# Chunk schedule of the GAT edge pass among the expert units, and pacing of its row gathers on the Pool queue

A Trainium2 kernel in raw Bass, reviewed for correctness before it was run.

## The reference

~~~python
import numpy as np
import jax
import jax.numpy as jnp
def _softmax(x, axis=-1):
    return jax.nn.softmax(x, axis=axis)
def _gelu(x):
    return jax.nn.gelu(x, approximate=True)
def _silu(x):
    return jax.nn.silu(x)
def _sigmoid(x):
    return jax.nn.sigmoid(x)
def _layernorm(x, axis=-1, eps=1e-05):
    m = jnp.mean(x, axis=axis, keepdims=True)
    v = jnp.var(x, axis=axis, keepdims=True)
    return (x - m) / jnp.sqrt(v + eps)
def _scatter_add(tgt, idx, src, axis=0):
    return tgt.at[idx].add(src)
def _segment_sum(src, seg, n):
    return jax.ops.segment_sum(src, seg, n)
kernel_name = 'mk_gps_d1_gnn_r8_853ba5'
def setup_inputs(seed: int=0):
    np.random.seed(seed)
    _w = jnp.asarray
    def _rec_inputs():
        import jax
        import jax.numpy as jnp
        _gk = jax.random.key(seed)
        x = -0.0003713 + 1 * jax.random.normal(jax.random.fold_in(_gk, 1), (12500, 256), jnp.float32)
        src = jax.random.randint(jax.random.fold_in(_gk, 2), (200000,), 0, 12500, jnp.int32)
        dst = jax.random.randint(jax.random.fold_in(_gk, 3), (200000,), 0, 12500, jnp.int32)
        _o = jnp.argsort(dst, stable=True)
        src = src[_o]
        dst = dst[_o]
        return (x, src, dst)
    x, src, dst = _rec_inputs()
    def _L0_gnn_setup():
        import jax, jax.numpy as jnp
        import numpy as np
        N_NODES = 6250
        N_EDGES = 100000
        D_IN = 256
        D_OUT = 256
        BN_EPS = 1e-05
        def _forward(x, edge_index, w1, b1, gamma, beta, w2, b2, w_gcn, b_gcn):
            n = x.shape[0]
            h = x @ w1.T + b1
            mean = jnp.mean(h, axis=0)
            var = jnp.var(h, axis=0)
            h = (h - mean) * jax.lax.rsqrt(var + BN_EPS) * gamma + beta
            h = jax.nn.relu(h)
            h = h @ w2.T + b2
            xw = h @ w_gcn.T
            src = jnp.concatenate([edge_index[0], jnp.arange(n, dtype=edge_index.dtype)])
            dst = jnp.concatenate([edge_index[1], jnp.arange(n, dtype=edge_index.dtype)])
            deg = jax.ops.segment_sum(jnp.ones_like(dst, dtype=xw.dtype), dst, num_segments=n)
            dinv = jnp.where(deg > 0, jax.lax.rsqrt(jnp.maximum(deg, 1.0)), 0.0)
            norm = dinv[src] * dinv[dst]
            msgs = xw[src] * norm[:, None]
            out = jax.ops.segment_sum(msgs, dst, num_segments=n) + b_gcn
            return out
        key = jax.random.key(seed)
        ks = jax.random.split(key, 8)
        x = jax.random.normal(ks[0], (N_NODES, D_IN), dtype=jnp.float32)
        edge_index = jax.random.randint(ks[1], (2, N_EDGES), 0, N_NODES, dtype=jnp.int64)
        s1 = 1.0 / np.sqrt(D_IN)
        s2 = 1.0 / np.sqrt(D_OUT)
        w1 = jax.random.uniform(ks[2], (D_OUT, D_IN), jnp.float32, -s1, s1)
        b1 = jax.random.uniform(ks[3], (D_OUT,), jnp.float32, -s1, s1)
        gamma = jnp.ones((D_OUT,), jnp.float32)
        beta = jnp.zeros((D_OUT,), jnp.float32)
        w2 = jax.random.uniform(ks[4], (D_OUT, D_OUT), jnp.float32, -s2, s2)
        b2 = jax.random.uniform(ks[5], (D_OUT,), jnp.float32, -s2, s2)
        w_gcn = jax.random.uniform(ks[6], (D_OUT, D_OUT), jnp.float32, -s2, s2)
        b_gcn = jnp.zeros((D_OUT,), jnp.float32)
        return {'x': x, 'edge_index': edge_index, 'w1': w1, 'b1': b1, 'gamma': gamma, 'beta': beta, 'w2': w2, 'b2': b2, 'w_gcn': w_gcn, 'b_gcn': b_gcn}
    _L0_gnn_all = _L0_gnn_setup()
    _L0_gnn_in = {k: v for k, v in _L0_gnn_all.items() if k in ('w1', 'b1', 'gamma', 'beta', 'w2', 'b2', 'w_gcn', 'b_gcn')}
    del _L0_gnn_all
    def _L0_mix_setup():
        import jax, jax.numpy as jnp
        import numpy as np
        D_MODEL = 256
        NUM_HEADS = 8
        DEPTH = D_MODEL // NUM_HEADS
        B, L = (32, 512)
        def _feature_map(x):
            return jax.nn.elu(x) + 1.0
        key = jax.random.key(seed)
        ks = jax.random.split(key, 9)
        sc = 1.0 / np.sqrt(D_MODEL)
        return {'x': jax.random.normal(ks[0], (B, L, D_MODEL), dtype=jnp.float32), 'wq': jax.random.normal(ks[1], (D_MODEL, D_MODEL), dtype=jnp.float32) * sc, 'bq': jnp.zeros((D_MODEL,), dtype=jnp.float32), 'wk': jax.random.normal(ks[2], (D_MODEL, D_MODEL), dtype=jnp.float32) * sc, 'bk': jnp.zeros((D_MODEL,), dtype=jnp.float32), 'wv': jax.random.normal(ks[3], (D_MODEL, D_MODEL), dtype=jnp.float32) * sc, 'bv': jnp.zeros((D_MODEL,), dtype=jnp.float32), 'wo': jax.random.normal(ks[4], (D_MODEL, D_MODEL), dtype=jnp.float32) * sc, 'bo': jnp.zeros((D_MODEL,), dtype=jnp.float32)}
    _L0_mix_all = _L0_mix_setup()
    _L0_mix_in = {k: v for k, v in _L0_mix_all.items() if k in ('wq', 'bq', 'wk', 'bk', 'wv', 'bv', 'wo', 'bo')}
    del _L0_mix_all
    def _L0_ffn_setup():
        import jax, jax.numpy as jnp
        import numpy as np
        B, N, D = (16, 512, 256)
        NUM_EXPERTS, TOP_K, HEADS = (4, 2, 4)
        N_EDGES = 131072
        LN_EPS = 1e-05
        def _layernorm(x, g, b):
            mu = x.mean(-1, keepdims=True)
            var = ((x - mu) ** 2).mean(-1, keepdims=True)
            return (x - mu) * jax.lax.rsqrt(var + LN_EPS) * g + b
        def _forward(x, edge_index, W_gat, att_src, att_dst, b_gat, ln_gamma, ln_beta, W1, b1, W2, b2):
            Bc, Nc, Dc = x.shape
            M = Bc * Nc
            x_flat = x.reshape(M, Dc)
            h = (x_flat @ W_gat).reshape(M, HEADS, NUM_EXPERTS)
            loops = jnp.arange(M, dtype=edge_index.dtype)
            src = jnp.concatenate([edge_index[0], loops])
            dst = jnp.concatenate([edge_index[1], loops])
            a_src = (h * att_src).sum(-1)
            a_dst = (h * att_dst).sum(-1)
            e = jax.nn.leaky_relu(a_src[src] + a_dst[dst], negative_slope=0.2)
            e_max = jax.ops.segment_max(e, dst, num_segments=M)
            ee = jnp.exp(e - e_max[dst])
            denom = jax.ops.segment_sum(ee, dst, num_segments=M)
            alpha = ee / (denom[dst] + 1e-16)
            msg = h[src] * alpha[:, :, None]
            agg = jax.ops.segment_sum(msg, dst, num_segments=M).reshape(M, HEADS * NUM_EXPERTS) + b_gat
            scores = _layernorm(agg, ln_gamma, ln_beta).reshape(M, HEADS, NUM_EXPERTS).mean(1)
            scores = scores.reshape(Bc, Nc, NUM_EXPERTS)
            topk_s, topk_i = jax.lax.top_k(scores, TOP_K)
            w = jax.nn.softmax(topk_s, axis=-1)
            out = jnp.zeros_like(x)
            for ei in range(NUM_EXPERTS):
                g = jnp.where(topk_i == ei, w, 0.0).sum(-1)
                hh = jax.nn.gelu(x @ W1[ei] + b1[ei], approximate=False)
                out = out + g[..., None] * (hh @ W2[ei] + b2[ei])
            return out
        key = jax.random.key(seed)
        ks = jax.random.split(key, 8)
        s = 0.05
        return {'x': jax.random.normal(ks[0], (B, N, D), jnp.float32), 'W_gat': jax.random.normal(ks[1], (D, HEADS * NUM_EXPERTS), jnp.float32) * s, 'att_src': jax.random.normal(ks[2], (HEADS, NUM_EXPERTS), jnp.float32) * s, 'att_dst': jax.random.normal(ks[3], (HEADS, NUM_EXPERTS), jnp.float32) * s, 'b_gat': jnp.zeros((HEADS * NUM_EXPERTS,), jnp.float32), 'ln_gamma': jnp.ones((HEADS * NUM_EXPERTS,), jnp.float32), 'ln_beta': jnp.zeros((HEADS * NUM_EXPERTS,), jnp.float32), 'W1': jax.random.normal(ks[4], (NUM_EXPERTS, D, 2 * D), jnp.float32) * s, 'b1': jnp.zeros((NUM_EXPERTS, 2 * D), jnp.float32), 'W2': jax.random.normal(ks[5], (NUM_EXPERTS, 2 * D, D), jnp.float32) * s, 'b2': jnp.zeros((NUM_EXPERTS, D), jnp.float32), 'edge_index': jax.random.randint(ks[6], (2, N_EDGES), 0, B * N, jnp.int32)}
    _L0_ffn_all = _L0_ffn_setup()
    _L0_ffn_in = {k: v for k, v in _L0_ffn_all.items() if k in ('W_gat', 'att_src', 'att_dst', 'b_gat', 'ln_gamma', 'ln_beta', 'W1', 'b1', 'W2', 'b2', 'edge_index')}
    del _L0_ffn_all
    return {'x': x, 'src': src, 'dst': dst, 'L0_gnn_w1': _L0_gnn_in['w1'], 'L0_gnn_b1': _L0_gnn_in['b1'], 'L0_gnn_gamma': _L0_gnn_in['gamma'], 'L0_gnn_beta': _L0_gnn_in['beta'], 'L0_gnn_w2': _L0_gnn_in['w2'], 'L0_gnn_b2': _L0_gnn_in['b2'], 'L0_gnn_w_gcn': _L0_gnn_in['w_gcn'], 'L0_gnn_b_gcn': _L0_gnn_in['b_gcn'], 'L0_mix_wq': _L0_mix_in['wq'], 'L0_mix_bq': _L0_mix_in['bq'], 'L0_mix_wk': _L0_mix_in['wk'], 'L0_mix_bk': _L0_mix_in['bk'], 'L0_mix_wv': _L0_mix_in['wv'], 'L0_mix_bv': _L0_mix_in['bv'], 'L0_mix_wo': _L0_mix_in['wo'], 'L0_mix_bo': _L0_mix_in['bo'], 'L0_ffn_W_gat': _L0_ffn_in['W_gat'], 'L0_ffn_att_src': _L0_ffn_in['att_src'], 'L0_ffn_att_dst': _L0_ffn_in['att_dst'], 'L0_ffn_b_gat': _L0_ffn_in['b_gat'], 'L0_ffn_ln_gamma': _L0_ffn_in['ln_gamma'], 'L0_ffn_ln_beta': _L0_ffn_in['ln_beta'], 'L0_ffn_W1': _L0_ffn_in['W1'], 'L0_ffn_b1': _L0_ffn_in['b1'], 'L0_ffn_W2': _L0_ffn_in['W2'], 'L0_ffn_b2': _L0_ffn_in['b2'], 'L0_ffn_edge_index': _L0_ffn_in['edge_index']}
def reference(x, src, dst, L0_gnn_w1, L0_gnn_b1, L0_gnn_gamma, L0_gnn_beta, L0_gnn_w2, L0_gnn_b2, L0_gnn_w_gcn, L0_gnn_b_gcn, L0_mix_wq, L0_mix_bq, L0_mix_wk, L0_mix_bk, L0_mix_wv, L0_mix_bv, L0_mix_wo, L0_mix_bo, L0_ffn_W_gat, L0_ffn_att_src, L0_ffn_att_dst, L0_ffn_b_gat, L0_ffn_ln_gamma, L0_ffn_ln_beta, L0_ffn_W1, L0_ffn_b1, L0_ffn_W2, L0_ffn_b2, L0_ffn_edge_index):
    import jax
    import jax.numpy as jnp
    def _L0_gnn_ref(x, edge_index, w1, b1, gamma, beta, w2, b2, w_gcn, b_gcn):
        import jax, jax.numpy as jnp
        import numpy as np
        N_NODES = 6250
        N_EDGES = 100000
        D_IN = 256
        D_OUT = 256
        BN_EPS = 1e-05
        def _forward(x, edge_index, w1, b1, gamma, beta, w2, b2, w_gcn, b_gcn):
            n = x.shape[0]
            h = x @ w1.T + b1
            mean = jnp.mean(h, axis=0)
            var = jnp.var(h, axis=0)
            h = (h - mean) * jax.lax.rsqrt(var + BN_EPS) * gamma + beta
            h = jax.nn.relu(h)
            h = h @ w2.T + b2
            xw = h @ w_gcn.T
            src = jnp.concatenate([edge_index[0], jnp.arange(n, dtype=edge_index.dtype)])
            dst = jnp.concatenate([edge_index[1], jnp.arange(n, dtype=edge_index.dtype)])
            deg = jax.ops.segment_sum(jnp.ones_like(dst, dtype=xw.dtype), dst, num_segments=n)
            dinv = jnp.where(deg > 0, jax.lax.rsqrt(jnp.maximum(deg, 1.0)), 0.0)
            norm = dinv[src] * dinv[dst]
            msgs = xw[src] * norm[:, None]
            out = jax.ops.segment_sum(msgs, dst, num_segments=n) + b_gcn
            return out
        return _forward(x, edge_index, w1, b1, gamma, beta, w2, b2, w_gcn, b_gcn)
    def _L0_mix_ref(x, wq, bq, wk, bk, wv, bv, wo, bo):
        import jax, jax.numpy as jnp
        import numpy as np
        D_MODEL = 256
        NUM_HEADS = 8
        DEPTH = D_MODEL // NUM_HEADS
        B, L = (32, 512)
        def _feature_map(x):
            return jax.nn.elu(x) + 1.0
        b, l, _ = x.shape
        q = (x @ wq + bq).reshape(b, l, NUM_HEADS, DEPTH)
        k = (x @ wk + bk).reshape(b, l, NUM_HEADS, DEPTH)
        v = (x @ wv + bv).reshape(b, l, NUM_HEADS, DEPTH)
        q = _feature_map(q)
        k = _feature_map(k)
        kv = jnp.einsum('blhd,blhe->bhde', k, v)
        k_sum = jnp.sum(k, axis=1)
        qkv = jnp.einsum('blhd,bhde->blhe', q, kv)
        normalizer = jnp.einsum('blhd,bhd->blh', q, k_sum) + 1e-06
        out = qkv / normalizer[..., None]
        out = out.reshape(b, l, D_MODEL)
        return out @ wo + bo
    def _L0_ffn_ref(x, W_gat, att_src, att_dst, b_gat, ln_gamma, ln_beta, W1, b1, W2, b2, edge_index):
        import jax, jax.numpy as jnp
        import numpy as np
        B, N, D = (16, 512, 256)
        NUM_EXPERTS, TOP_K, HEADS = (4, 2, 4)
        N_EDGES = 131072
        LN_EPS = 1e-05
        def _layernorm(x, g, b):
            mu = x.mean(-1, keepdims=True)
            var = ((x - mu) ** 2).mean(-1, keepdims=True)
            return (x - mu) * jax.lax.rsqrt(var + LN_EPS) * g + b
        def _forward(x, edge_index, W_gat, att_src, att_dst, b_gat, ln_gamma, ln_beta, W1, b1, W2, b2):
            Bc, Nc, Dc = x.shape
            M = Bc * Nc
            x_flat = x.reshape(M, Dc)
            h = (x_flat @ W_gat).reshape(M, HEADS, NUM_EXPERTS)
            loops = jnp.arange(M, dtype=edge_index.dtype)
            src = jnp.concatenate([edge_index[0], loops])
            dst = jnp.concatenate([edge_index[1], loops])
            a_src = (h * att_src).sum(-1)
            a_dst = (h * att_dst).sum(-1)
            e = jax.nn.leaky_relu(a_src[src] + a_dst[dst], negative_slope=0.2)
            e_max = jax.ops.segment_max(e, dst, num_segments=M)
            ee = jnp.exp(e - e_max[dst])
            denom = jax.ops.segment_sum(ee, dst, num_segments=M)
            alpha = ee / (denom[dst] + 1e-16)
            msg = h[src] * alpha[:, :, None]
            agg = jax.ops.segment_sum(msg, dst, num_segments=M).reshape(M, HEADS * NUM_EXPERTS) + b_gat
            scores = _layernorm(agg, ln_gamma, ln_beta).reshape(M, HEADS, NUM_EXPERTS).mean(1)
            scores = scores.reshape(Bc, Nc, NUM_EXPERTS)
            topk_s, topk_i = jax.lax.top_k(scores, TOP_K)
            w = jax.nn.softmax(topk_s, axis=-1)
            out = jnp.zeros_like(x)
            for ei in range(NUM_EXPERTS):
                g = jnp.where(topk_i == ei, w, 0.0).sum(-1)
                hh = jax.nn.gelu(x @ W1[ei] + b1[ei], approximate=False)
                out = out + g[..., None] * (hh @ W2[ei] + b2[ei])
            return out
        return _forward(x, edge_index, W_gat, att_src, att_dst, b_gat, ln_gamma, ln_beta, W1, b1, W2, b2)
    edge_index = jnp.stack([src, dst])
    xn = _layernorm(x, axis=-1)
    x = x + _L0_gnn_ref(xn, edge_index, L0_gnn_w1, L0_gnn_b1, L0_gnn_gamma, L0_gnn_beta, L0_gnn_w2, L0_gnn_b2, L0_gnn_w_gcn, L0_gnn_b_gcn) + _L0_mix_ref(xn[None], L0_mix_wq, L0_mix_bq, L0_mix_wk, L0_mix_bk, L0_mix_wv, L0_mix_bv, L0_mix_wo, L0_mix_bo)[0]
    x = x + _L0_ffn_ref(_layernorm(x, axis=-1)[None], L0_ffn_W_gat, L0_ffn_att_src, L0_ffn_att_dst, L0_ffn_b_gat, L0_ffn_ln_gamma, L0_ffn_ln_beta, L0_ffn_W1, L0_ffn_b1, L0_ffn_W2, L0_ffn_b2, L0_ffn_edge_index)[0]
    return x
_drawn_inputs = setup_inputs
def setup_inputs(seed=0):
    import zlib
    import numpy as np
    out = dict(_drawn_inputs(seed))
    spreads = {'L0_gnn_gamma': (1.0, 0.2),
     'L0_gnn_beta': (0.0, 0.1),
     'L0_gnn_b_gcn': (0.0, 0.1),
     'L0_mix_bq': (0.0, 2.0),
     'L0_mix_bk': (0.0, 2.0),
     'L0_mix_bv': (0.0, 0.1),
     'L0_mix_bo': (0.0, 0.1),
     'L0_ffn_b_gat': (0.0, 0.1),
     'L0_ffn_ln_gamma': (1.0, 0.2),
     'L0_ffn_ln_beta': (0.0, 0.1),
     'L0_ffn_b1': (0.0, 0.1),
     'L0_ffn_b2': (0.0, 0.1)}
    factors = {'L0_gnn_b1': 64.0, 'L0_mix_wq': 11.285}
    for name, (base, spread) in spreads.items():
        noise = np.random.default_rng([zlib.crc32(name.encode()), seed]).standard_normal(out[name].shape)
        drawn = base * np.exp(spread * noise) if base else spread * noise
        out[name] = jnp.asarray(drawn.astype(out[name].dtype))
    for name, factor in factors.items():
        out[name] = (out[name] * factor).astype(out[name].dtype)
    return out
~~~

## The kernel before

This version passed the check below.

Parts that the change does not touch are left out, as marked.

~~~python
from contextlib import ExitStack, nullcontext
import concourse.bass as bass
from concourse import mybir
F32 = mybir.dt.float32
I32 = mybir.dt.int32
U32 = mybir.dt.uint32
U16 = mybir.dt.uint16
BF16 = mybir.dt.bfloat16
ALU = mybir.AluOpType
ACT = mybir.ActivationFunctionType
AX = mybir.AxisListType
N = 12500
D = 256
P = 128
TN = 125
NT = N // TN
SUB = 4
BN = SUB * TN
NB = N // BN
KC = D // P
HD = 32
EPS = 1e-5
E_GCN, GCN_P = 200000, 125
E_GAT, GAT_P = 131072, 128
GCN_C, GAT_C = E_GCN // GCN_P, E_GAT // GAT_P
BATCH = 8
HALVES = 2
ROUND = BATCH * HALVES
# ... lines 29 to 31 left out
UNIT_GCN = 1
S_GCN = steps_for(E_GCN, UNIT_GCN)
G_GCN = -(-S_GCN // P)
NE, FF = 4, 512
MC = FF // P
GH = 4
BIG = 1e30
GW = GH * NE
ROW = GW + GH
TROW = ROW + GH
TWIDE = 128
SELF = 1 << 14
HALF = E_GAT // P
GC = -(-(E_GAT + N) // P)
LIST = P * GC
LOW, TOP = 10, 17
EARLY = 21
HEAD = 2
# ... lines 50 to 55 left out
class Mem:
# ... lines 57 to 59 left out
    def clear(self):
# ... lines 61 to 67 left out
        for s in self.sems:
            self.nc.release_semaphore(s)
    def sb(self, name, shape, dt=F32):
        return self.ctx.enter_context(self.nc.sbuf_tensor(name, shape, dt))
    def ps(self, name, shape, dt=F32):
        return self.ctx.enter_context(self.nc.psum_tensor(name, shape, dt))
    def sem(self, name):
        self.sems.append(self.nc.alloc_semaphore(name))
        return self.sems[-1]
    def gather_sem(self, name):
        self.kept.append(self.nc.alloc_semaphore(name))
        return self.kept[-1]
    def dram(self, name, shape, dt=F32):
        return self.nc.dram_tensor(name, shape, dt).ap()
# ... lines 82 to 302 left out
def first_half(nc, K, A):
    HB = 16
# ... lines 305 to 511 left out
def table_rows(nc, K, A):
    with ExitStack() as ctx:
# ... lines 514 to 524 left out
        G = G_GCN
# ... lines 526 to 544 left out
        TABLE = 16 + G
# ... lines 546 to 548 left out
        with nc.Block() as block:
# ... lines 550 to 619 left out
            def _(dve):
# ... lines 621 to 657 left out
                ins = dve.tensor_scalar(first_i[:], first[:], float(E_GCN), None, ALU.min)
                assert n[0] == TABLE
                ins.then_inc(t_s, 1)
                dve.tensor_scalar(node0[:], tile[:], float(TN), None, ALU.mult).then_inc(t_s, 1)
# ... lines 662 to 688 left out
HIST = MIX2 + NB * W2 + 10
SLOTS = S_GCN // 2
def gather_mix(nc, K, A):
    RING, HB = 4, 16
    with ExitStack() as ctx:
# ... lines 694 to 697 left out
        hot_s, mm_s, add_s = (m.sem("g_" + s) for s in ("hot", "mm", "add"))
        got = [m.gather_sem(f"g_got{h}") for h in range(RING)]
        area = m.sb("m_area", [P, 9148])
        def part(at, size, shape=None, **kw):
# ... lines 702 to 748 left out
        X = [K.so_x[:, b] for b in range(2)]
# ... lines 750 to 765 left out
        sorted_out = side(TOP + 1, 0)
        assert sorted_out == 1
        flat = K.so_x[:].rearrange("p b c -> p (b c)")
        K.goes, K.opens, K.cut = (flat[:, 4 * HALF - (i + 1) * GC:4 * HALF - i * GC] for i in range(3))
        K.gat_src = own[:, 0:GC].bitcast(U32)
        with nc.Block() as block:
            @block.gpsimd
            def _(pool):
                pool.iota(loops, [[-1, HALF]], base=E_GAT - 1, channel_multiplier=-HALF).then_inc(made, 1)
                pool.iota(odd[:], [[1, 1]], base=0, channel_multiplier=1).then_inc(made, 1)
                for g in range(S_GCN // 4):
                    if g >= RING:
                        pool.wait_ge(mm_s, 2 * (g - RING + 1))
                    for j in range(4):
                        pool.indirect_dma_start(out=rows[:, g % RING, j], out_offset=None, in_=K.table,
                                                in_offset=bass.IndirectOffsetOnAxis(
                                                    ap=K.gcn_srcT[:, 4 * g + j:4 * g + j + 1], axis=0)
                                                ).then_inc(got[g % RING], 16)
            @block.sync
            def _(sp):
# ... lines 786 to 834 left out
            def _(pe):
                def gathered(p):
                    g, j = divmod(p, 2)
                    if j == 0:
                        pe.wait_ge(hot_s, g + 1)
                        pe.wait_ge(got[g % RING], 64 * (g // RING + 1))
                    if p >= 4:
                        pe.wait_ge(add_s, 2 * p - 6)
# ... lines 843 to 1085 left out
            def _(dve):
# ... lines 1087 to 1184 left out
                def sorter():
# ... lines 1186 to 1262 left out
                    for j in range(LOW - 1, -1, -1):
                        compare(X[b], X[1 - b], 1 << j, 2 * HALF)
                        b = 1 - b
                        yield
                    assert b == sorted_out and n[0] == merge0 + 36
                def lists():
                    nb = [0]
# ... lines 1270 to 1312 left out
                    add(p, tiles[p % 2 * 2:p % 2 * 2 + 2])
                    k, r = divmod(p - MIX1, W1)
                    if 0 <= k < NB:
                        if r in (1, 3):
                            q_sum(k, r // 2)
                        elif r in (4, 6, 8, 10):
                            k_sum(k, (r - 4) // 2)
                    middle(p - MIX1 - NB * W1)
                    k, r = divmod(p - MIX2, W2)
                    if 0 <= k < NB:
                        second(k, r)
                    numbers(p - HIST + 3)
                    if 0 <= p - HIST < half * W3:
                        degrees(p - HIST)
                    if p % 2 == 0:
                        next(order, None)
                    if p >= HIST - 40 and p % 2 == 1:
                        next(after, None)
                dve.wait_ge(used, half)
                dve.tensor_copy(by_tile[0:NT], pa[0:NT, q]).then_inc(last_s, 1)
                dve.wait_ge(lastp, 1)
                dve.tensor_copy(cnt2[q], pa[q, 0:NT]).then_inc(last_s, 1)
                dve.wait_ge(lastp, 3)
                dve.wait_ge(last_s, 2)
                dve.tensor_copy(tot[:], pb[:, 0:NT]).then_inc(last_s, 1)
                dve.tensor_tensor(upto[q], cnt2[q], pc[q, 0:NT], ALU.add).then_inc(last_s, 1)
                dve.wait_ge(last_s, 4)
                dve.tensor_tensor_scan(ends[:], tot[:], tot[:], 0.0, ALU.add, ALU.bypass).then_inc(last_s, 1)
                dve.wait_ge(last_s, 5)
                dve.tensor_tensor(ends[:], ends[:], tot[:], ALU.subtract).then_inc(last_s, 1)
                dve.wait_ge(last_s, 6)
                dve.tensor_tensor(upto[q], upto[q], ends[q], ALU.add).then_inc(last_s, 1)
                dve.wait_ge(last_s, 7)
                dve.tensor_scalar(ends[:], K.iota[:, 0:NT], float(TN), K.part[:], ALU.mult, ALU.add).then_inc(last_s, 1)
                dve.wait_ge(last_s, 8)
                dve.wait_ge(one_s, 4)
                dve.tensor_tensor(K.gat_last[q], upto[q], ends[q], ALU.add).then_inc(last_s, 1)
def second_norm(nc, K, A):
    with ExitStack() as ctx:
        m = Mem(nc, ctx)
        wg = m.sb("wg", [P, KC, GW])
        att = m.sb("att", [P, 2, GW])
        pre = m.sb("c_pre", [P, 2, SUB, D])
        x1 = m.sb("c_x1", [P, 2, SUB, D])
        xf = m.sb("c_xf", [P, 2, SUB, D])
        xfT = m.sb("c_xfT", [P, 2, KC, BN])
        st6 = m.sb("c_st6", [P, SUB, 6])
        mv = m.sb("c_mv", [P, 2, SUB, 2])
        rs = m.sb("c_rs", [P, 2, SUB, 2])
        hg = m.sb("c_hg", [P, NT, GW])
        prod = m.sb("c_prod", [P, NT, GW])
        trow = m.sb("c_trow", [P, NT, TROW])
        ptr = m.ps("c_ptr", [P, 2, KC, 512])
        ph = m.ps("c_ph", [P, 2, 512])
        S = {n: m.sem("c_" + n) for n in (
            "w", "x1", "st", "mv", "eps", "root", "rec", "xf", "turned", "xfT", "h", "h_sb", "prod", "row", "trow", "out", "pass")}
        l_in = [m.sem(f"c_in{s}") for s in range(2)]
        x1_s = [m.sem(f"c_x1s{s}") for s in range(2)]
        xf_s = [m.sem(f"c_xfs{s}") for s in range(2)]
        with nc.Block() as block:
            @block.sync
            def _(sp):
                sp.dma_start(wg[:], A.W_gat.rearrange("(c p) o -> p c o", p=P)).then_inc(S["w"], 16)
                for n, a in enumerate((A.att_src, A.att_dst)):
                    sp.dma_start(att[:, n], a.rearrange("(o h) e -> o (h e)", o=1).to_broadcast([P, GW])
                                 ).then_inc(S["w"], 16)
                def load(k, i, s):
                    sp.wait_ge(S["x1"], k * SUB + SUB)
                    for p0, p1 in ((0, 120), (120, TN)):
                        sp.dma_start(pre[p0:p1, s], K.pre_d[bass.ds(k, 1)].rearrange("a p j f -> p (a j) f")[p0:p1]
                                     ).then_inc(l_in[s], 16)
                def store(k, i, s):
                    sp.wait_ge(S["x1"], k * SUB + 3 * SUB)
                    for p0, p1 in ((0, 120), (120, TN)):
                        sp.dma_start(K.x1_d[bass.ds(k, 1)].rearrange("a p j f -> p (a j) f")[p0:p1], x1[p0:p1, s]
                                     ).then_inc(x1_s[s], 16)
                    sp.wait_ge(S["xfT"], k * KC + KC)
                    sp.dma_start(K.xfT_d[bass.ds(k, 1)].rearrange("a p c n -> p (a c) n"), xfT[:, s]
                                 ).then_inc(xf_s[s], 16)
                load(0, 0, 0)
                load(1, 0, 1)
                with sp.Fori(0, (NB - 3) // 2) as i:
                    for s in range(2):
                        load(i * 2 + 2 + s, i + 1, s)
                        store(i * 2 + s, i, s)
                load(NB - 1, 0, 0)
                store(NB - 3, 0, 0)
                store(NB - 2, 0, 1)
                store(NB - 1, 0, 0)
                for s in range(2):
                    sp.wait_ge(x1_s[s], 32 * ((NB + 1 - s) // 2))
                    sp.wait_ge(xf_s[s], 16 * ((NB + 1 - s) // 2))
                sp.wait_ge(S["trow"], 1)
                sp.dma_start(K.gtab.rearrange("(t p) f -> p t f", p=TN)[:, :, 0:TROW], trow[0:TN]).then_inc(S["out"], 16)
                sp.wait_ge(S["out"], 16)
            @block.vector
            def _(dve):
                dve.sem_inc(S["x1"], 2 * SUB)
                dve.wait_ge(S["w"], 16 * 3)
                def statistics(k, i, s):
                    dve.wait_ge(l_in[s], i * 32 + 32)
                    dve.wait_ge(x1_s[s], i * 32)
                    for j in range(SUB):
                        t = k * SUB + j
                        dve.scalar_tensor_tensor(x1[0:TN, s, j], K.acc[0:TN, bass.ds(t, 1), :].rearrange("p a f -> p (a f)"),
                                                 K.dinv[0:TN, bass.ds(t, 1)], pre[0:TN, s, j], ALU.mult, ALU.add
                                                 ).then_inc(S["x1"], 1)
                    dve.wait_ge(S["x1"], k * SUB + 3 * SUB)
                    for j in range(SUB):
                        dve.bn_stats(st6[0:TN, j], x1[0:TN, s, j]).then_inc(S["st"], 1)
                    dve.wait_ge(S["st"], k * SUB + SUB)
                    dve.sem_inc(S["pass"], 1)
                    for j in range(SUB):
                        dve.bn_aggr(mv[0:TN, s, j], st6[0:TN, j]).then_inc(S["mv"], 1)
                    dve.wait_ge(S["mv"], k * SUB + SUB)
                    dve.tensor_scalar(rs[0:TN, s, :, 0], mv[0:TN, s, :, 1], EPS, None, ALU.add).then_inc(S["eps"], 1)
                def normalise(k, i, s):
                    dve.wait_ge(S["root"], k + 1)
                    dve.reciprocal(rs[0:TN, s, :, 0], rs[0:TN, s, :, 1]).then_inc(S["rec"], 1)
                    dve.wait_ge(S["rec"], k + 1)
                    dve.wait_ge(S["turned"], i * (2 * KC))
                    for j in range(SUB):
                        dve.tensor_scalar(xf[0:TN, s, j], x1[0:TN, s, j], mv[0:TN, s, j, 0:1], rs[0:TN, s, j, 0:1],
                                          ALU.subtract, ALU.mult).then_inc(S["xf"], 1)
                    dve.wait_ge(S["xf"], k * SUB + SUB)
                statistics(0, 0, 0)
                with dve.Fori(0, NB // 2) as i:
                    statistics(i * 2 + 1, i, 1)
                    normalise(i * 2, i, 0)
                    statistics(i * 2 + 2, i + 1, 0)
                    normalise(i * 2 + 1, i, 1)
                normalise(NB - 1, NB // 2, 0)
                dve.wait_ge(S["h_sb"], NB)
                v4 = "p t (h e) -> p t h e"
                n = 0
                shape = [TN, NT, GW]
                dve.tensor_copy(trow[0:TN, :, 0:GW], hg[0:TN]).then_inc(S["row"], 1)
                for a, out in ((0, trow[0:TN, :, GW:ROW]), (1, trow[0:TN, :, ROW:TROW])):
                    dve.tensor_tensor(prod[0:TN], hg[0:TN], att[0:TN, a].unsqueeze(1).to_broadcast(shape), ALU.mult
                                      ).then_inc(S["prod"], 1)
                    dve.wait_ge(S["prod"], a + 1)
                    dve.tensor_reduce(out, prod[0:TN].rearrange(v4, h=GH), AX.X, ALU.add).then_inc(S["row"], 1)
                    dve.wait_ge(S["row"], a + 2)
                dve.sem_inc(S["trow"], 1)
            @block.scalar
            def _(act):
                def roots(k, s):
                    act.wait_ge(S["eps"], k + 1)
                    act.activation(rs[0:TN, s, :, 1], rs[0:TN, s, :, 0], ACT.Sqrt).then_inc(S["root"], 1)
                def body(k, i, s):
                    if not (isinstance(k, int) and k == NB - 1):
                        roots(k + 1, 1 - s)
                    act.wait_ge(xf_s[s], i * 16)
                    for c in range(KC):
                        act.wait_ge(S["turned"], k * KC + c + 1)
                        act.copy(xfT[:, s, c], ptr[:, s, c, 0:BN]).then_inc(S["xfT"], 1)
                    act.wait_ge(S["h"], k + 1)
                    act.copy(hg[0:TN, bass.ds(k * SUB, SUB), :], ph[0:TN, s, 0:SUB * GW].rearrange("p (j o) -> p j o", j=SUB)
                             ).then_inc(S["h_sb"], 1)
                roots(0, 0)
                blocks(act, body)
            @block.tensor
            def _(pe):
                pe.wait_ge(S["w"], 16 * 3)
                def body(k, i, s):
                    pe.wait_ge(S["xf"], k * SUB + SUB)
                    pe.wait_ge(S["xfT"], i * (2 * KC))
                    for c in range(KC):
                        for j in range(SUB):
                            mm = pe.transpose(ptr[:, s, c, j * TN:(j + 1) * TN], xf[0:TN, s, j, c * P:(c + 1) * P],
                                              K.ident[0:TN, 0:TN])
                        mm.then_inc(S["turned"], 1)
                    pe.wait_ge(S["xfT"], k * KC + KC)
                    pe.wait_ge(S["h_sb"], i * 2)
                    for j in range(SUB):
                        for c in range(KC):
                            mm = pe.matmul(ph[0:TN, s, j * GW:(j + 1) * GW], xfT[:, s, c, j * TN:(j + 1) * TN], wg[:, c],
                                           start=c == 0, stop=c == KC - 1, skip_group_check=True)
                    mm.then_inc(S["h"], 1)
                blocks(pe, body)
class Expert:
    def __init__(self, m):
        self.w1 = m.sb("f_w1", [P, NE, KC, FF])
        self.w2 = m.sb("f_w2", [P, NE, MC, D])
        self.b1 = m.sb("f_b1", [P, NE, MC])
        self.b2 = m.sb("f_b2", [P, NE, D])
        self.xfT = m.sb("f_xfT", [P, 2, KC, BN])
        self.hh = m.sb("f_hh", [P, 2, MC, BN])
    def up(self, pe, ph, s, e, o):
        for c in range(KC):
            mm = pe.matmul(ph[:, o, 0:BN], self.w1[:, e, c, o * P:(o + 1) * P], self.xfT[:, s, c],
                           start=c == 0, stop=c == KC - 1)
        return mm
    def down(self, pe, py, e, j):
        for c in range(MC):
            mm = pe.matmul(py[0:TN, e % 2, j // 2, (j % 2) * D:(j % 2 + 1) * D], self.hh[:, e % 2, c, j * TN:(j + 1) * TN],
                           self.w2[:, e, c], start=c == 0, stop=c == MC - 1, skip_group_check=True)
        return mm
def gat_experts(nc, K, A):
    W = 34
    chunks = GC // W
    units = EARLY * NE
    at_unit = [4 + 31 * c // 10 for c in range(chunks) if 5 + 31 * c // 10 < units]
    with ExitStack() as ctx:
        m = Mem(nc, ctx)
        X = K.expert
        rows = m.sb("n_rows", [P, 3, W, TWIDE])
        first = m.sb("n_first", [P, TWIDE])
        zero = m.sb("n_zero", [P, TROW])
        am = m.sb("n_am", [P, GH, W])
        ad = m.sb("n_ad", [P, 2, GH, W])
        e_ = m.sb("n_e", [P, GH, W])
        mx = m.sb("n_mx", [P, 2, GH, W + 1])
        wf = m.sb("n_wf", [P, 2, GH, W])
        x = m.sb("n_x", [P, GW, W])
        o_ = m.sb("n_o", [P, 2, W, TROW])
        x1 = m.sb("p_x1", [P, 2, SUB, D])
        xb = m.sb("p_xb", [P, SUB, D])
        ob = m.sb("p_ob", [P, 2, SUB, NE, D])
        ph = m.ps("p_ph", [P, MC, 512])
        py = m.ps("p_py", [P, 2, 2, 512])
        head_s, v, exp_s, max_s, eaten, zeroed = (m.sem("n_" + s) for s in ("head", "v", "exp", "max", "eaten", "zeroed"))
        w_s, up_s, hh_s, down_s, xb_s, ob_s = (m.sem("p_" + s) for s in ("w", "up", "hh", "down", "xb", "ob"))
        got = [m.gather_sem(f"n_got{s}") for s in range(3)]
        stored = [m.sem(f"n_stored{s}") for s in range(2)]
        in_x = [m.sem(f"p_in_x{s}") for s in range(2)]
        in_1 = [m.sem(f"p_in_1{s}") for s in range(2)]
        kept = [m.sem(f"p_kept{s}") for s in range(2)]
        TO_EXP, ALL = 15, 36
        OBS = NE * 2
        with nc.Block() as block:
            @block.gpsimd
            def _(pool):
                pool.indirect_dma_start(out=first[:], out_offset=None, in_=K.gtab,
                                        in_offset=bass.IndirectOffsetOnAxis(ap=K.gat_head[:, 0:1], axis=0)
                                        ).then_inc(head_s, 16)
                for c in range(chunks):
                    if c >= 3:
                        pool.wait_ge(eaten, c - 2)
                    for j in range(W):
                        pool.indirect_dma_start(out=rows[:, c % 3, j], out_offset=None, in_=K.gtab,
                                                in_offset=bass.IndirectOffsetOnAxis(
                                                    ap=K.gat_src[:, c * W + j:c * W + j + 1], axis=0)
                                                ).then_inc(got[c % 3], 16)
            @block.sync
            def _(sp):
                def load(k):
                    s = k % 2
                    if k >= 2:
                        sp.wait_ge(up_s, (k - 1) * NE * MC)
                    sp.dma_start(X.xfT[:, s], K.xfT_d[k].rearrange("p c n -> p c n")).then_inc(in_x[s], 16)
                    if k >= 2:
                        sp.wait_ge(xb_s, (k - 1) * NE)
                    rows_in_two(sp, x1[:, s], K.x1_d[k], in_1[s])
                def keep(c):
                    sp.wait_ge(v, (c + 1) * ALL)
                    sp.wait_ge(max_s, c + 1)
                    sp.dma_start(K.gout[0:LIST].rearrange("(p c) f -> p c f", p=P)[:, c * W:(c + 1) * W], o_[:, c % 2]
                                 ).then_inc(stored[c % 2], 16)
                for e in range(NE):
                    sp.dma_start(X.w1[:, e], A.W1[e].rearrange("(c p) o -> p c o", p=P)).then_inc(w_s, 16)
                    sp.dma_start(X.w2[:, e], A.W2[e].rearrange("(c p) o -> p c o", p=P)).then_inc(w_s, 16)
                    sp.dma_start(X.b2[:, e], A.b2f[e:e + 1].to_broadcast([P, D])).then_inc(w_s, 16)
                    with nc.allow_non_contiguous_dma(reason="biases"):
                        sp.dma_start(X.b1[:, e], A.b1f[e].rearrange("(c p) -> p c", p=P)).then_inc(w_s, 16)
                load(0)
                load(1)
                sp.wait_ge(zeroed, 1)
                sp.dma_start(K.gout[LIST:LIST + P], zero[:]).then_inc(zeroed, 16)
                for u in range(units):
                    if u - 1 in at_unit:
                        keep(at_unit.index(u - 1))
                    k, e = divmod(u, NE)
                    if e == NE - 1:
                        if k + 2 < EARLY:
                            load(k + 2)
                        sp.wait_ge(ob_s, (k + 1) * OBS)
                        rows_in_two(sp, K.o_d[k], ob[:, k % 2], kept[k % 2])
                for c in range(len(at_unit), chunks):
                    keep(c)
                for s in range(2):
                    sp.wait_ge(stored[s], 16 * ((chunks + 1 - s) // 2))
                    sp.wait_ge(kept[s], 32 * ((EARLY + 1 - s) // 2))
                sp.wait_ge(zeroed, 17)
            @block.tensor
            def _(pe):
                pe.wait_ge(w_s, 64 * NE)
                def up(k, e):
                    for o in range(MC):
                        n = k * (NE * MC) + e * MC + o
                        if n >= MC:
                            pe.wait_ge(hh_s, n - MC + 1)
                        X.up(pe, ph, k % 2, e, o).then_inc(up_s, 1)
                def down(k, e):
                    pe.wait_ge(hh_s, k * (NE * MC) + (e + 1) * MC)
                    if k or e >= 2:
                        pe.wait_ge(ob_s, k * OBS + (e - 1) * 2)
                    for j in range(SUB):
                        X.down(pe, py, e, j).then_inc(down_s, 1)
                for k in range(EARLY):
                    pe.wait_ge(in_x[k % 2], 16 * (k // 2 + 1))
                    up(k, 0)
                    for e in range(NE):
                        if e + 1 < NE:
                            up(k, e + 1)
                        down(k, e)
            @block.vector
            def _(dve):
                n = [0]
                def step(ins, wait=True):
                    n[0] += 1
                    ins.then_inc(v, 1)
                    if wait:
                        dve.wait_ge(v, n[0])
                def to_exponents(c):
                    s, q, span = c % 3, c % 2, slice(c * W, (c + 1) * W)
                    by_col = rows[:, s].rearrange("p w f -> p f w")
                    opens, cut = (t[:, span].unsqueeze(1).to_broadcast([P, GH, W]) for t in (K.opens, K.cut))
                    if c == 0:
                        step(dve.memset(mx[:, q, :, 0:1], -BIG))
                        dve.wait_ge(head_s, 16)
                    else:
                        step(dve.tensor_copy(mx[:, q, :, 0:1], mx[:, 1 - q, :, W:W + 1]))
                    dve.wait_ge(got[s], 16 * W * (c // 3 + 1))
                    step(dve.tensor_tensor(am[:], by_col[:, ROW:TROW], opens, ALU.mult))
                    for h in range(GH):
                        last = first[:, ROW + h:ROW + h + 1] if c == 0 else ad[:, 1 - q, h, W - 1:W]
                        step(dve.tensor_tensor_scan(ad[:, q, h], K.goes[:, span], am[:, h], last, ALU.mult, ALU.add),
                             wait=h == GH - 1)
                    step(dve.tensor_tensor(e_[:], ad[:, q], by_col[:, GW:ROW], ALU.add))
                    step(dve.scalar_tensor_tensor(e_[:], e_[:], 0.2, e_[:], ALU.mult, ALU.max))
                    dve.wait_ge(max_s, max(c - 1, 0))
                    for h in range(GH):
                        step(dve.tensor_tensor_scan(mx[:, q, h, 1:W + 1], K.cut[:, span], e_[:, h], mx[:, q, h, 0:1],
                                                    ALU.add, ALU.max), wait=h == GH - 1)
                    step(dve.tensor_tensor(wf[:, 0], e_[:], mx[:, q, :, 1:W + 1], ALU.subtract), wait=False)
                    step(dve.tensor_tensor(wf[:, 1], mx[:, q, :, 0:W], cut, ALU.add))
                    step(dve.tensor_tensor(wf[:, 1], wf[:, 1], mx[:, q, :, 1:W + 1], ALU.subtract), wait=False)
                    assert n[0] == c * ALL + TO_EXP
                def sums(c):
                    s, q = c % 3, c % 2
                    by_col = rows[:, s].rearrange("p w f -> p f w")
                    dve.wait_ge(exp_s, c + 1)
                    heads = [P, GH, NE, W]
                    step(dve.tensor_tensor(x[:].rearrange("p (h e) w -> p h e w", h=GH),
                                           by_col[:, 0:GW].rearrange("p (h e) w -> p h e w", h=GH),
                                           wf[:, 0].unsqueeze(2).to_broadcast(heads), ALU.mult))
                    dve.sem_inc(eaten, 1)
                    if c >= 2:
                        dve.wait_ge(stored[q], 16 * (c // 2))
                    for g in range(ROW):
                        h = g // NE if g < GW else g - GW
                        step(dve.tensor_tensor_scan(o_[:, q, :, g], wf[:, 1, h], x[:, g] if g < GW else wf[:, 0, h],
                                                    0.0 if c == 0 else o_[:, 1 - q, W - 1, g:g + 1], ALU.mult, ALU.add),
                             wait=g == ROW - 1)
                    assert n[0] == (c + 1) * ALL
                def take(k, e):
                    s = k % 2
                    if e == 0:
                        dve.wait_ge(in_1[s], 32 * (k // 2 + 1))
                        if k >= 2:
                            dve.wait_ge(kept[s], 32 * (k // 2))
                    if k or e:
                        dve.wait_ge(ob_s, k * OBS + e * 2)
                    dve.tensor_tensor(xb[0:TN], x1[0:TN, s], X.b2[0:TN, e].unsqueeze(1).to_broadcast([TN, SUB, D]), ALU.add
                                      ).then_inc(xb_s, 1)
                    dve.wait_ge(xb_s, k * NE + e + 1)
                    for a in range(2):
                        pair = slice(2 * a, 2 * a + 2)
                        dve.wait_ge(down_s, (k * NE + e) * SUB + 2 * a + 2)
                        dve.tensor_tensor(ob[0:TN, s, pair, e], py[0:TN, e % 2, a].rearrange("p (j f) -> p j f", j=2),
                                          xb[0:TN, pair], ALU.add).then_inc(ob_s, 1)
                dve.memset(zero[:], 0.0).then_inc(zeroed, 1)
                dve.wait_ge(w_s, 64 * NE)
                for u in range(units):
                    take(*divmod(u, NE))
                    if u - 1 in at_unit:
                        sums(at_unit.index(u - 1))
                    if u in at_unit:
                        to_exponents(at_unit.index(u))
                for c in range(len(at_unit), chunks):
                    to_exponents(c)
                    sums(c)
                q = (chunks - 1) % 2
                step(dve.tensor_copy(K.tail[:, 0], o_[:, q, W - 1, 0:ROW]))
                step(dve.tensor_copy(K.tail[:, 1, 0:GW].rearrange("p (h e) -> p h e", h=GH),
                                     mx[:, q, :, W:W + 1].to_broadcast([P, GH, NE])))
                step(dve.tensor_copy(K.tail[:, 1, GW:ROW], mx[:, q, :, W]))
                step(dve.tensor_copy(K.tail[:, 2], K.whole[:].to_broadcast([P, ROW])))
            @block.scalar
            def _(act):
                def gelu(k, e):
                    if k or e >= 2:
                        act.wait_ge(down_s, (k * NE + e - 1) * SUB)
                    for o in range(MC):
                        act.wait_ge(up_s, k * (NE * MC) + e * MC + o + 1)
                        act.activation(X.hh[:, e % 2, o], ph[:, o, 0:BN], ACT.Gelu, bias=X.b1[:, e, o:o + 1]).then_inc(hh_s, 1)
                def chunk(c):
                    act.wait_ge(v, c * ALL + TO_EXP)
                    act.activation(wf[:], wf[:], ACT.Exp).then_inc(exp_s, 1)
                    if c >= 2:
                        act.wait_ge(stored[c % 2], 16 * (c // 2))
                    act.copy(o_[:, c % 2, :, ROW:TROW].rearrange("p w h -> p h w"), mx[:, c % 2, :, 1:W + 1]
                             ).then_inc(max_s, 1)
                act.wait_ge(w_s, 64 * NE)
                for u in range(units):
                    gelu(*divmod(u, NE))
                    if u - 1 in at_unit:
                        chunk(at_unit.index(u - 1))
                for c in range(len(at_unit), chunks):
                    chunk(c)
def gat_finish(nc, K):
    with ExitStack() as ctx:
        m = Mem(nc, ctx)
        ends = m.sb("f_ends", [P, 3, P])
        mx = m.sb("f_mx", [P, P + 1])
        sums = m.sb("f_sums", [P, P + 1])
        wf = m.sb("f_wf", [P, 2, P])
        x = m.sb("f_x", [P, P])
        carry = m.sb("f_carry", [P, 2, ROW])
        row = m.sb("f_row", [P, TROW])
        new = m.sb("f_new", [P, TROW])
        two = m.sb("f_two", [P, 2, GH])
        part = m.sb("f_part", [P, 2, ROW])
        pt = m.ps("f_pt", [P, 3, P])
        pb = m.ps("f_pb", [P, 2, ROW])
        turned, v, exp_s, had, sent = (m.sem("f_" + s) for s in ("turned", "v", "exp", "had", "sent"))
        got = m.gather_sem("f_got")
        r = slice(0, ROW)
        with nc.Block() as block:
            @block.gpsimd
            def _(pool):
                pool.indirect_dma_start(out=row[:], out_offset=None, in_=K.gout,
                                        in_offset=bass.IndirectOffsetOnAxis(ap=K.gat_head[:, 1:2], axis=0)
                                        ).then_inc(had, 16)
                pool.wait_ge(v, 19)
                pool.indirect_dma_start(out=K.gout, out_offset=bass.IndirectOffsetOnAxis(ap=K.gat_head[:, 1:2], axis=0),
                                        in_=new[:], in_offset=None).then_inc(sent, 16)
                pool.wait_ge(sent, 16)
                for t in range(NT):
                    pool.indirect_dma_start(out=K.gsum[:, t], out_offset=None, in_=K.gout,
                                            in_offset=bass.IndirectOffsetOnAxis(ap=K.gat_last[:, t:t + 1], axis=0)
                                            ).then_inc(got, 16)
                pool.wait_ge(got, 16 * NT)
            @block.tensor
            def _(pe):
# ... lines 1759 to 1771 left out
            def _(dve):
# ... lines 1773 to 1802 left out
                step(dve.tensor_tensor(new[:, 0:ROW], part[:, 0], part[:, 1], ALU.add))
                assert n[0] == 19
def finale(nc, K, A):
    late, ready = list(range(EARLY, NB)), list(range(EARLY))
# ... lines 1807 to 1812 left out
    RING = 3
    with ExitStack() as ctx:
        m = Mem(nc, ctx)
        X = K.expert
# ... lines 1817 to 1838 left out
        NY, NO = NE * SUB * 2, (NE - 1) * SUB
# ... lines 1840 to 2076 left out
_ARGS = {
# ... lines 2078 to 2085 left out
_TURNED = {"L0_gnn_w1": "w1T", "L0_gnn_w_gcn": "wgT"}
def kernel(**inputs):
# ... lines 2088 to 2093 left out
    A = types.SimpleNamespace()
# ... lines 2095 to 2097 left out
    for name, a in given:
        arrays[f"in_{name}"] = a
        A.__dict__[name] = nc.dram_tensor(f"in_{name}", a.shape, _mybir.dt.from_np(a.dtype), kind="ExternalInput").ap()
    A.out = nc.dram_tensor("out_x", (N, D), _mybir.dt.float32, kind="ExternalOutput").ap()
# ... lines 2102 to 2105 left out
~~~

## The change

The edge pass of `gat_experts` has 33 chunks, which the earlier version spread over 26 expert units with the rest run as a tail. The new `at_unit` spaces them 12/5 units apart, so every chunk hides inside the 84 units, and an assert checks that the last one fits. On the Pool queue, each run of `REST` (17) gathers is followed by a wait that lets the queue drain to about one outstanding gather. Gather traffic then arrives in shorter bursts beside the expert loads and stores.

~~~diff
--- before.py
+++ after.py
@@ -1509,11 +1509,13 @@
                            self.w2[:, e, c], start=c == 0, stop=c == MC - 1, skip_group_check=True)
         return mm
 def gat_experts(nc, K, A):
     W = 34
+    REST = W // 2
     chunks = GC // W
     units = EARLY * NE
-    at_unit = [4 + 31 * c // 10 for c in range(chunks) if 5 + 31 * c // 10 < units]
+    at_unit = [4 + 12 * c // 5 for c in range(chunks)]
+    assert at_unit[-1] + 1 < units
     with ExitStack() as ctx:
         m = Mem(nc, ctx)
         X = K.expert
         rows = m.sb("n_rows", [P, 3, W, TWIDE])
@@ -1553,8 +1555,10 @@
                         pool.indirect_dma_start(out=rows[:, c % 3, j], out_offset=None, in_=K.gtab,
                                                 in_offset=bass.IndirectOffsetOnAxis(
                                                     ap=K.gat_src[:, c * W + j:c * W + j + 1], axis=0)
                                                 ).then_inc(got[c % 3], 16)
+                        if (j + 1) % REST == 0:
+                            pool.wait_ge(got[c % 3], 16 * (c // 3 * W + j))
             @block.sync
             def _(sp):
                 def load(k):
                     s = k % 2
~~~

## The check

The check is the build for the chip, then a run in the instruction-level simulator with its race detector on. The run must end, and the outputs must be finite and agree with the reference within bounds. The ways it can end:

A. it passes
B. a data race: two accesses to the same memory (SBUF, PSUM or DRAM) that nothing orders, a PSUM bank conflict among them
C. a semaphore race: a wait that different increments can meet, or an increment or clear that is not ordered with a wait and can change what the wait sees
D. deadlock or hang: instructions wait on each other for ever, whether the build finds the cycle, the simulator stops, or the run times out
E. NaN or inf turns up in an output or on the way
F. wrong values: finite, but they differ from the reference by more than the check allows
G. a read of memory that was never written or still holds another tile's data, or an access out of bounds
H. the build refuses the kernel: no space, an operand or instruction that the hardware rules do not allow, or a check of the builder such as low-precision accumulation
I. the chip stops the program with an error

## The review, before the run

**Schedule numbers.** `GC` = ceil(143572/128) = 1122, so `chunks` = 33 and `units` = 84. The old list held chunks 0..25. The new one runs 4, 6, 8, 11, 13, 16, … up to 4 + 384//5 = 80, and 81 < 84 satisfies the assert. Gaps are 2 or 3, so `at_unit.index` is unambiguous. `sums(c)` at unit u+1 always precedes `to_exponents(c+1)`. The three tail loops over `range(len(at_unit), chunks)` become empty, and the last `keep` falls at u = 81.

**Cross-engine order under the tighter spacing.**
- `wf` is a single buffer. Exp on ACT waits for `v` at `c * ALL + TO_EXP`, `sums` waits for `exp_s`, and the next write to `wf` comes later on DVE. Safe.
- `mx` has two slots. Its scan waits for `max_s` ≥ c-1. The earlier write touches only column 0, which ACT does not copy. Safe.
- `o_` has two slots, guarded by `stored[q]` ≥ 16*(c//2) on both DVE and ACT. `keep(c)` waits for both `v` and `max_s`. Safe.
- The asserts on `n[0]` still hold: 15 steps, then 36 per chunk.
- No cycle appears. At unit u, SP waits only for work of unit u or earlier. ACT issues `gelu(u)` before `chunk`. PE needs hh of its unit, `ob_s` of earlier units, and loads that SP issued earlier (`w_s`, `in_x`). The old tail already ran chunks back to back.

**Row slots.** `rows[:, c % 3]` is refilled after `pool.wait_ge(eaten, c - 2)`. `eaten` rises after the multiply that last reads the slot has completed. The consumer waits for the whole count, `16 * W * (c // 3 + 1)`. No data race follows from the change.

**New Pool waits, the place that deserves least trust.** The line is `pool.wait_ge(got[c % 3], 16 * (c // 3 * W + j))`, executed after gather j has been issued.
- Chunk 0, j = 16: 17 gathers have been issued on `got[0]`, worth 272, and the wait asks for 256.
- Chunk 0, j = 33: 34 have been issued, worth 544, and the wait asks for 528.
- Chunk 3, j = 16: the base of 544 is settled through `eaten`. The wait asks for 800 while 816 can arrive.

The threshold is reachable from gathers already issued, so it cannot hang. It is, however, one gather short of everything outstanding on that semaphore.

Nothing states which gathers supply the 256. If increments are taken whole, any 16 of the 17 can meet it. If engines post separately, increments from all 17, some of them partial, can also meet it. The Trainium skill's page "DMA: Bandwidth & Descriptors" says that gathers on one queue are not ordered in completion. It also says a shared count does not tell which transfer landed, and advises one semaphore per in-flight slot.

At j = 33 the candidates may be fewer: 16 of the first 17 were seen at the first wait, but still not which ones.

No data depends on this throttle, because the reader waits for the full count. The values would therefore be right. A checker that asks whether a wait identifies its increments has grounds to reject it all the same.

The visible DMA waits elsewhere avoid this shape. `gather_mix` waits for 64 per four gathers with one semaphore per ring slot. `stored`, `kept`, `in_x` and `in_1` are split per slot, with the next issue gated behind the consumer. `w_s` and the `got` of `gat_finish` are waited at their totals. Only the new line waits for part of an in-flight group.

This suspicion is not closed by any line. It would be closed by `j + 1`, or by a separate semaphore per group of 17 that is waited at its full count. The remaining route to a pass is that the simulator treats Pool-queue completions as FIFO, or ignores ambiguous waits that guard no data.

**Others.** Shapes, dtypes, allocations, PSUM banks and arithmetic are unchanged. No new read of unwritten memory appears, and the build gains only waits.

Chances: A 0.23, B 0.03, C 0.67, D 0.02, E 0.01, F 0.01, G 0.01, H 0.01, I 0.01.

Forecast: C.

## The result

The version failed with a semaphore race.

~~~text
SemaphoreRace: Pool (I-39755) waits for semaphore $249 n_got0 >= 256, which can be met by Pool (I-39704) (incremented it to 16), Pool (I-39707) (incremented it to 32), Pool (I-39710) (incremented it to 48), Pool (I-39713) (incremented it to 64), Pool (I-39716) (incremented it to 80), Pool (I-39719) (incremented it to 96), Pool (I-39722) (incremented it to 112), Pool (I-39725) (incremented it to 128), Pool (I-39728) (incremented it to 144), Pool (I-39731) (incremented it to 160), Pool (I-39734) (incremented it to 176), Pool (I-39737) (incremented it to 192), Pool (I-39740) (incremented it to 208), Pool (I-39743) (incremented it to 224), Pool (I-39746) (incremented it to 240), Pool (I-39749) (incremented it to 256) and also by Pool (I-39707) (incremented it to 32), Pool (I-39710) (incremented it to 48), Pool (I-39713) (incremented it to 64), Pool (I-39716) (incremented it to 80), Pool (I-39719) (incremented it to 96), Pool (I-39722) (incremented it to 112), Pool (I-39725) (incremented it to 128), Pool (I-39728) (incremented it to 144), Pool (I-39731) (incremented it to 160), Pool (I-39734) (incremented it to 176), Pool (I-39737) (incremented it to 192), Pool (I-39740) (incremented it to 208), Pool (I-39743) (incremented it to 224), Pool (I-39746) (incremented it to 240), Pool (I-39 [cut]
~~~

## The repair

A later version passed the same check. Against the failing version:

~~~diff
--- before.py
+++ after.py
@@ -1504,19 +1504,18 @@
                            start=c == 0, stop=c == KC - 1)
         return mm
     def down(self, pe, py, e, j):
         for c in range(MC):
             mm = pe.matmul(py[0:TN, e % 2, j // 2, (j % 2) * D:(j % 2 + 1) * D], self.hh[:, e % 2, c, j * TN:(j + 1) * TN],
                            self.w2[:, e, c], start=c == 0, stop=c == MC - 1, skip_group_check=True)
         return mm
 def gat_experts(nc, K, A):
     W = 34
-    REST = W // 2
     chunks = GC // W
     units = EARLY * NE
     at_unit = [4 + 12 * c // 5 for c in range(chunks)]
     assert at_unit[-1] + 1 < units
     with ExitStack() as ctx:
         m = Mem(nc, ctx)
         X = K.expert
         rows = m.sb("n_rows", [P, 3, W, TWIDE])
         first = m.sb("n_first", [P, TWIDE])
@@ -1550,20 +1549,18 @@
                                         ).then_inc(head_s, 16)
                 for c in range(chunks):
                     if c >= 3:
                         pool.wait_ge(eaten, c - 2)
                     for j in range(W):
                         pool.indirect_dma_start(out=rows[:, c % 3, j], out_offset=None, in_=K.gtab,
                                                 in_offset=bass.IndirectOffsetOnAxis(
                                                     ap=K.gat_src[:, c * W + j:c * W + j + 1], axis=0)
                                                 ).then_inc(got[c % 3], 16)
-                        if (j + 1) % REST == 0:
-                            pool.wait_ge(got[c % 3], 16 * (c // 3 * W + j))
             @block.sync
             def _(sp):
                 def load(k):
                     s = k % 2
                     if k >= 2:
                         sp.wait_ge(up_s, (k - 1) * NE * MC)
                     sp.dma_start(X.xfT[:, s], K.xfT_d[k].rearrange("p c n -> p c n")).then_inc(in_x[s], 16)
                     if k >= 2:
                         sp.wait_ge(xb_s, (k - 1) * NE)
~~~

## Which parts matter

Each of these was run through the same check:

- only the part of the repair at lines 1559 to 1560 (from `if (j + 1) % REST == 0:`) of the failing version: passed the check

## Why

**The fault.** Two lines in the gather loop cause it:

`if (j + 1) % REST == 0:`
`pool.wait_ge(got[c % 3], 16 * (c // 3 * W + j))`

With `W = 34` and `REST = W // 2`, the branch is taken at j = 16 and j = 33 of every chunk. Each gather increments its semaphore through `.then_inc(got[c % 3], 16)`.

**The first occurrence, counted.** In chunk 0 at j = 16, the loop has issued gathers j = 0 to 16. That is 17 gathers, worth 272 on `got[0]`. The wait asks for 16 * (0 + 16) = 256, which is 16 gathers out of 17. This agrees with the message's "waits for semaphore $249 n_got0 >= 256".

The first set in the message runs from I-39704 to I-39749 in steps of three, which is 16 instructions. The second set starts at I-39707, so it leaves out the first gather and still reaches the threshold. The text is cut before that set ends. By the same step of three its last member would be I-39752, the 17th gather, just ahead of the wait I-39755.

All 17 gathers can be in flight on one semaphore, and no line orders their completions. When the wait passes, up to 16 increments can still be missing, and nothing says which gather or gathers they belong to. The checker rejects a wait that different sets of increments can meet.

**The same shape elsewhere.** At j = 33 of chunk 0, 34 gathers are worth 544 and the wait asks for 528. It too is one gather short, and the arithmetic repeats in later chunks. The message shows only the first place.

**The repair.** It deletes the condition, the wait under it and the constant `REST`. The run of parts decides between them: removing only the wait at lines 1559 to 1560 passed. `REST` is then an unused number, and deleting it has nothing to do with the fault. The new `at_unit` list and its assert remain in both passing versions, so the tighter chunk schedule is not the cause either.

**Cure or silence.** The wait guarded no data. The Vector engine reads a slot only after `dve.wait_ge(got[s], 16 * W * (c // 3 + 1))`, the full total for that chunk. The Pool engine refills a slot only after `pool.wait_ge(eaten, c - 2)`. Both orderings were there before and still stand, and the remaining wait on `got` asks for everything that can have been issued by then on that semaphore. Deleting the wait therefore removes the ambiguity itself and hides no hazard. What is lost is the pacing of the gathers.

**If pacing is wanted.** Replacing `j` by `j + 1` in the threshold would ask for all gathers issued so far on that semaphore, which leaves one possible set. It would also wait for every row gather then in flight at each stop. Not run.

**Not settled.** Whether the pacing would have helped the timing, and whether the checker would have reported the j = 33 waits separately, are not shown.

## On a chip

On a chip this wait would do no harm to the results: whichever gathers are outstanding, it only shifts when the Pool engine issues the next one, because the reader waits for the full count. Only the checker objects here. This rests on the code's `got` and `eaten` waits; no chip run is shown.

## The review in hindsight

The review named the cause and chose the right letter. The deciding step was the count "17 gathers have been issued on `got[0]`, worth 272, and the wait asks for 256", followed by "any 16 of the 17 can meet it". The message prints that threshold, one such set of gathers and most of a second before it is cut.

It kept apart two questions that are easily merged. The wait can always be met, so there is no hang. It does not say what it was met by, so it is ambiguous. The review also saw that no data hangs on the throttle, and still did not let that close the suspicion.

The way out it left open, that completions on the Pool queue might be taken as FIFO or that waits guarding no data might be ignored, was answered by the run: the checker does neither here. Its clearance of the new `at_unit` schedule is borne out by the partial repair, which kept that schedule and passed. The `j + 1` alternative it offered is not run.

## What to carry to other kernels

When a change adds a throttle on DMAs, add up every increment already issued on that semaphore and compare the sum with the threshold. Where the transfers still in flight are not ordered among themselves, a threshold below the sum can be met by different ones, and the race detector rejected such a wait here although no data depended on it. The Trainium skill's page "DMA: Bandwidth & Descriptors" gives the ground: transfers on one queue are not ordered in completion, so a shared count short of the full total does not tell which one landed. Check that the wait asks for everything that can have been issued by then, or that each transfer in flight has its own semaphore; whether the data are ordered is a separate check.
